# A change to a kernel

A Trainium2 kernel in raw Bass. Each change is traced through the code before it is run; then its result is given, and at the end why.

## The inputs

From the reference program:

~~~python
kernel_name = 'mk_conv_seq_d4_conv_nchw512_r2_6983b7'
~~~

The reference program's inputs, by name, type and shape:

~~~text
x: float32 [8, 256, 32, 32]
L0_conv_w_proj: float32 [256, 768]
L0_conv_b_proj: float32 [768]
L0_conv_w_out: float32 [256, 256]
L0_conv_b_out: float32 [256]
L1_conv_gn_w: float32 [256]
L1_conv_gn_b: float32 [256]
L1_conv_wq: float32 [256, 256]
L1_conv_bq: float32 [256]
L1_conv_wk: float32 [256, 256]
L1_conv_bk: float32 [256]
L1_conv_wv: float32 [256, 256]
L1_conv_bv: float32 [256]
L1_conv_wo: float32 [256, 256]
L1_conv_bo: float32 [256]
L2_conv_f_w: float32 [256, 256]
L2_conv_f_b: float32 [256]
L2_conv_g_w: float32 [256, 256]
L2_conv_g_b: float32 [256]
L2_conv_h_w: float32 [256, 256]
L2_conv_h_b: float32 [256]
L2_conv_o_w: float32 [256, 256]
L2_conv_o_b: float32 [256]
L3_conv_w_qk: float32 [256, 256]
L3_conv_b_qk: float32 [256]
L3_conv_w_v: float32 [256, 256]
L3_conv_b_v: float32 [256]
L3_conv_mix_weight: float32 [2, 32]
L3_conv_w_out: float32 [256, 256]
L3_conv_bn_weight: float32 [256]
L3_conv_bn_bias: float32 [256]
~~~

## The kernel

This version passes the check below. Parts that the changes do not touch are left out, as marked.

~~~python
from contextlib import ExitStack
import concourse.bass as bass
from concourse import mybir
F32 = mybir.dt.float32
F32R = mybir.dt.float32r
ALU = mybir.AluOpType
ACT = mybir.ActivationFunctionType
X = mybir.AxisListType.X
P = 128
B = 8
C = 256
N = 1024
CT = C // P
NT = N // P
HALF = N // 2
HEADS = 8
D = C // HEADS
G = P // D
NG = HEADS // G
IMAX = 96
NMAX = 2 * NT
K0 = IMAX + NMAX
HT = NT // 2
SEG = D // HT
UNITS = [(g, half) for g in range(NG) for half in range(2)]
SUMMED = 6
POOL_BOTH = (1, 2, 4)
DEPTH = 4
SLOTS = 3
WIN = 16
POOLED = 16
N2 = POOLED * POOLED
def adder(g, half, jt, pair):
    if jt == 0 or jt >= SUMMED:
        return None
    if (g, half) == UNITS[-1]:
        return "vector"
    return "pool" if pair == 0 or jt in POOL_BOTH else "vector"
def next_unit(g, half):
    k = UNITS.index((g, half)) + 1
    return UNITS[k] if k < len(UNITS) else None
# ... lines 42 to 47 stand in the diff
    return g, h, HT * half + t
def tensor_steps():
    s = [("qk0", t, g) for g in range(NG) for t in range(2)]
    for k in range(G * HT):
        s += [("v0", k // 3 - 1)] if k in (3, 6, 9, 12) else []
        s += [("s0", *rows_of(UNITS[0], k))]
# ... lines 54 to 62 stand in the diff
        s += [("pv0", *u, NT - 1), ("m0", *next_unit(*u)), ("den0", *u)] if next_unit(*u) else (
            [("den0", *u), ("pv0", *u, NT - 1)])
    s += [("ex0", *UNITS[-1]), ("out0", 1)]
    for layer in (1, 2):
# ... lines 67 to 74 left out
        s += [("pv", layer, NT - 2)]
        s += [("den", layer, 1), ("pv", layer, NT - 1)]
    s += [("kt", 0), ("kt", 1), ("qv",), ("mt",), ("g",), ("smt", 0), ("smt", 1), ("z", 0), ("z", 1)]
    return s
def scalar_steps():
# ... lines 80 to 88 stand in the diff
        s += [("std", layer)] + [("norm_hi", layer, k, ct) for k in range(2) for ct in range(CT)]
        s += [("qk_hi", layer, t, ct) for t in range(2) for ct in range(CT)]
        s += [("v_hi", 1, 0)] if layer == 1 else []
# ... lines 92 to 98 left out
    s += [("kt_exp", 0), ("x_hi", 0), ("x_hi", 1), ("kt_exp", 1), ("mix_exp",), ("smt_hi", 0), ("g_hi", 0), ("g_hi", 1)]
    s += [("smt_hi", 1), ("z_kept", 0), ("z_kept", 1)]
    return s
# ... lines 102 to 108 stand in the diff
            s += [("rec0", *last), ("rows0", *last)] if last and jt == 0 else []
            s += [("res", *last)] if last and jt == 2 else []
            s += [("x1", 0, ct) for ct in range(CT)] if u == UNITS[-1] and jt == 5 else []
# ... lines 112 to 121 stand in the diff
    for layer in (1, 2):
        s += [("mv", layer, 0), ("mv", layer, 1)]
        s += [("gn_dev",), ("gn",)] if layer == 1 else []
# ... lines 125 to 147 left out
    s += [("win_sum", 1), ("win_rec", 1), ("sm", 1)]
    s += [("mix", k) for k in range(4)] + [("mix_sum",), ("mix_rec",), ("mix_pi",)]
    s += [("smt_lo", 0), ("g_lo", 0), ("g_lo", 1), ("smt_lo", 1)]
# ... lines 151 to 158 stand in the diff
    def __init__(self, names):
        assert len(set(names)) == len(names)
        self.names, self.count, self.place = names, len(names), {n: k + 1 for k, n in enumerate(names)}
    def at(self, b, *name):
        return (b + 1) * self.count + self.place[name]
    def before(self, b, *name):
        return b * self.count + self.place[name]
    def start(self):
        self.todo = list(self.names)
# ... lines 168 to 178 stand in the diff
        "qk": ("vector", "qk_lo", *rest), "s": ("vector", "max", *rest), "v": ("vector", "v_lo", *rest),
# ... lines 180 to 186 stand in the diff
                    L3_bn_w, L3_bn_b, out):
# ... lines 188 to 201 stand in the diff
    w3f_dram = nc.dram_tensor("w3f_scratch", (P, CT, 2 * C), F32, kind="Internal").ap()
    wo3_dram = nc.dram_tensor("wo3_scratch", (P, CT, C), F32, kind="Internal").ap()
    x3_dram = nc.dram_tensor("x3_scratch", (B, P, CT, N), F32, kind="Internal").ap()
    with ExitStack() as ctx:
# ... lines 206 to 234 left out
        mask8 = sb("mask8", [NMAX, NT])
# ... lines 236 to 244 left out
        raw = sb("raw", [P, N])
# ... lines 246 to 254 left out
        side, rows0, fin_side = shared["side"], shared["rows0"], shared["fin_side"]
# ... lines 256 to 259 left out
        stage, p0, qk_r, fin_qk = (shared[n] for n in ("stage", "p0", "qk_r", "fin_qk"))
# ... lines 261 to 272 left out
        fin_rest, stack = shared["fin_rest"], shared["stack"]
        fin = [(v[:, 0], v[:, 1]) for v in (fin_side, fin_qk[:, 1], fin_split, fin_qk[:, 0],
                                            fin_rest[:, 0], fin_rest[:, 1], fin_rest[:, 2])]
        fin.append((zbuf[:], act[:]))
# ... lines 277 to 284 stand in the diff
        maxima = small[:, 0:G * NT]
        negmax = small[:, 32:32 + G * NMAX].rearrange("p (h s t) -> p h s t", h=G, s=2)
        stats = small[:, 96:120].rearrange("p (t k s) -> p t k s", t=CT, k=2)
        mv = small[:, 120:124].rearrange("p (t s) -> p t s", t=CT)
        mh = sb("mh", [P, G, NT], F32R)
# ... lines 290 to 295 left out
        weights_in = [sem(f"weights_in{k}") for k in range(13)]; vectors_in = sem("vectors_in"); consts_made = sem("consts_made")
        setup_tensor = sem("setup_tensor"); setup_scalar = sem("setup_scalar"); setup_vector = sem("setup_vector")
        tensor_done = sem("tensor_done"); scalar_done = sem("scalar_done")
        vector_done = sem("vector_done"); pool_done = sem("pool_done")
        w3_kept = sem("w3_kept"); w3_back = sem("w3_back")
        x_loaded = sem("x_loaded"); act_loaded = sem("act_loaded")
        stacked = [[sem(f"stacked{g}{h}") for h in range(G)] for g in range(NG)]
# ... lines 303 to 307 left out
        U = CT * C
# ... lines 309 to 311 left out
        def _(sp):
            sp.dma_start(stage[:, 0:3 * U].rearrange("p (t n) -> p t n", t=CT),
                         L0_w_proj.rearrange("(t p) n -> p t n", p=P)).then_inc(weights_in[0], 16)
# ... lines 315 to 386 left out
        def _(pool):
# ... lines 388 to 413 left out
            pe.memset(win_r[:, 0:1], 1.0).then_inc(pool_done, gps.count)
            with pool.Fori(0, B) as b:
                gps.start()
                for u in UNITS:
                    for jt in range(1, SUMMED):
# ... lines 419 to 425 stand in the diff
                                if adder(*u, jt - 1, pair) == "pool":
                                    pool.wait_ge(pool_done, gps.at(b, "add0", *u, jt - 1, pair))
                                else:
                                    pool.wait_ge(vector_done, vector.at(b, "add0", *u, jt - 1, pair))
                            total = acc0[:, u[1], pair, :]
# ... lines 431 to 436 stand in the diff
                for k in range(10):
                    half, part = divmod(k, 5)
                    if part == 0:
                        pool.wait_ge(vector_done, vector.at(b, "x", 2, half, 1))
                        y = slice(half * POOLED, (half + 1) * POOLED)
                        rows = slice(half * POOLED // 2, (half + 1) * POOLED // 2)
                        below = slice(max(rows.start, 1), rows.stop)
                        above = slice(below.start - 1, below.stop - 1)
                    if k:
                        pool.wait_ge(pool_done, gps.at(b, "pool", k - 1, CT - 1))
                    for ct in range(CT):
# ... lines 448 to 454 left out
                        pe.tensor_tensor(o, i0, i1, op).then_inc(pool_done, gps.one("pool", k, ct))
# ... lines 456 to 458 left out
                pe.tensor_tensor(w, w, win_r[:, 0:w4].rearrange("p (w a) -> p w a", a=1).broadcast_to((P, w4, WIN)),
                                 ALU.mult).then_inc(pool_done, gps.one("sm", 0))
                assert not gps.todo
        @block.scalar
        def _(act_e):
            sc = nc.scalar
# ... lines 465 to 471 stand in the diff
                for s in range(3):
                    sc.activation(w0h[:, ct, s, :].rearrange("p (h d) -> p h d", h=HEADS), w0[:, ct, s], ID
                                  ).then_inc(setup_scalar, 1)
            act_e.wait_ge(weights_in[1], 16)
            sc.activation(wo0h[:].rearrange("p t n -> p (t n)"), stage[:, 3 * U:4 * U], ID).then_inc(setup_scalar, 1)
            act_e.wait_ge(consts_made, 16)
            sc.activation(ones_r[:], ones[:], ID).then_inc(setup_scalar, 1)
            sc.activation(max_in[:], raw[:], ID).then_inc(setup_scalar, 1)
            flat = lambda w: w[:].rearrange("p t n -> p (t n)")
            for k, dst in enumerate((flat(wqk[1, "q", "h"]), flat(wqk[1, "k", "h"]), acc0[:, 0, 0, 0:U],
                                     flat(wqk[2, "q", "h"]), flat(wqk[2, "k", "h"]), acc0[:, 0, 1, 0:U],
                                     flat(w3h), None, flat(wo3))):
                act_e.wait_ge(setup_tensor, k + 1)
                src = tile[k % SLOTS][:, 0:U]
                src3 = src.rearrange("p (t n) -> p t n", t=CT)
                if k == 7:
                    sc.activation(w3f[:, :, C:], src3, ID).then_inc(setup_scalar, 1)
                else:
                    sc.activation(dst, src, ID).then_inc(setup_scalar, 1)
                if k == 6:
                    sc.activation(w3f[:, :, 0:C], src3, ID).then_inc(setup_scalar, 1)
            for k in range(2):
                act_e.wait_ge(setup_tensor, 10 + k)
                sc.activation(flat(wqk[1 + k, "v", "h"]), tile[k][:, 0:U], ID).then_inc(setup_scalar, 1)
            act_e.wait_ge(vectors_in, 16 * NVEC)
            sc.activation(b3_parts[:], b3row[:, 0:C], ID).then_inc(setup_scalar, 1)
            act_e.wait_ge(x_loaded, 16)
            act_e.wait_ge(setup_tensor, 12)
            for ct in range(CT):
                sc.activation(xh[:, ct, :], x_in[:, ct, :], ID).then_inc(setup_scalar, 1)
            sc.activation(pairs[:, 46:47], ones[:, 0:1], ID).then_inc(scalar_done, scalar.count)
            with act_e.Fori(0, B) as b:
                scalar.start()
                def qk0_hi(t, g):
                    sc.activation(qk_r[:, t, 0, g, :], tile_wait(b, "qk0", t, g), ID, bias=col(("bq0", "bk0")[t], g)
# ... lines 507 to 510 left out
                act_e.wait_ge(vector_done, vector.before(b, "x_lo", 1))
                for k in range(4):
                    sc.activation(v0[:, 2 * k:2 * k + 2, :].rearrange("p t n -> p (t n)"), tile_wait(b, "v0", k)[:, 0:HALF],
                                  ID).then_inc(scalar_done, scalar.one("v0_kept", k))
                def summed(u, jt, pair):
                    if jt >= SUMMED:
                        act_e.wait_ge(tensor_done, tensor.at(b, "den0", *u))
                    elif adder(*u, max(jt, 1), pair) == "pool":
# ... lines 519 to 551 stand in the diff
                res_hi(*UNITS[-1])
                for layer in (1, 2):
                    act_e.wait_ge(vector_done, vector.at(b, "var", layer))
                    sc.activation(y2, veps, ACT.Sqrt).then_inc(scalar_done, scalar.one("std", layer))
                    act_e.wait_ge(vector_done, vector.at(b, "shift", layer))
# ... lines 557 to 561 left out
                    for t in range(2):
                        for ct in range(CT):
                            sc.activation(qk_r[:, t, 0, ct, :], tile_wait(b, "qk", layer, t, ct), ID,
                                          bias=col(f"b{'qk'[t]}{layer}", ct)
                                          ).then_inc(scalar_done, scalar.one("qk_hi", layer, t, ct))
                    def v_hi(l, k):
                        sc.activation(vh[:, 4 * k:4 * k + 4, :].rearrange("p t n -> p (t n)"),
                                      tile_wait(b, "v", l, k), ID).then_inc(scalar_done, scalar.one("v_hi", l, k))
                    def feat_hi(k):
                        dst = side[:, 0] if layer == 1 else xh
                        for ct in range(CT):
                            act_e.wait_ge(vector_done, vector.at(b, "x", layer, k, ct))
# ... lines 574 to 579 left out
                    sc.activation(pairs[:, 46:47], ones[:, 0:1], ACT.Exp).then_inc(scalar_done, scalar.one("exp_table", layer))
                    def pv_out(half):
                        act_e.wait_ge(tensor_done, tensor.at(b, "pv", layer, 4 * half + 3))
                        if half:
                            act_e.wait_ge(vector_done, vector.at(b, "x", layer, 0, 1))
                        sc.activation(raw[:], pv[:], ID).then_inc(scalar_done, scalar.one("pv_out", layer, half))
                    scale = float(C) ** -0.5 if layer == 1 else 1.0
                    for n in range(NT):
                        if n >= 2:
                            act_e.wait_ge(tensor_done, tensor.at(b, "pv", layer, n - 2))
# ... lines 590 to 593 left out
                        scores = tile_wait(b, "st", layer, n)
# ... lines 595 to 630 left out
            act_e.wait_ge(bn_steps, 3)
            sc.activation(y2, veps, ACT.Sqrt).then_inc(bn_steps, 1)
            act_e.wait_ge(bn_steps, 11)
            for b in FIN_ORDER:
                if b < B - 1:
                    act_e.wait_ge(bn_in[b], 32)
                z = fin[b][0]
                for ct in range(CT):
                    sc.activation(z[:, ct, :], z[:, ct, :], ID, bias=col("bnshift", ct),
                                  scale=col("bnscale", ct)).then_inc(bn_scaled, 1)
        @block.vector
        def _(dve):
            ve = nc.vector
            TT, STT, TS = ve.tensor_tensor, ve.scalar_tensor_tensor, ve.tensor_scalar
# ... lines 645 to 648 left out
            for ct in range(CT):
                for s in range(3):
                    v = lambda w: w[:, ct, s, :].rearrange("p (h d) -> p h d", h=HEADS)
                    TT(v(w0l), w0[:, ct, s], f(v(w0h)), ALU.subtract).then_inc(setup_vector, 1)
            TT(flat(wo0l), stage[:, 3 * U:4 * U], f(flat(wo0h)), ALU.subtract).then_inc(setup_vector, 1)
            for k, hi, lo in ((0, wqk[1, "q", "h"], wqk[1, "q", "l"]), (1, wqk[1, "k", "h"], wqk[1, "k", "l"]),
# ... lines 655 to 657 left out
                TT(flat(lo), tile[k % SLOTS][:, 0:U], f(flat(hi)), ALU.subtract).then_inc(setup_vector, 1)
            for k in range(2):
                dve.wait_ge(setup_scalar, 20 + k)
                TT(flat(wqk[1 + k, "v", "l"]), tile[k][:, 0:U], f(flat(wqk[1 + k, "v", "h"])), ALU.subtract
                   ).then_inc(setup_vector, 1)
            dve.wait_ge(setup_tensor, 12)
# ... lines 664 to 669 stand in the diff
                    TS(v(dst), v(heads_mask), mixcol[:, src:src + 1], None, ALU.mult).then_inc(setup_vector, 1)
            TT(gn_rest[:], ident[:], gn_avg[:], ALU.subtract).then_inc(setup_vector, 1)
# ... lines 672 to 684 stand in the diff
                TT(xl[:, ct, :], x_in[:, ct, :], f(xh[:, ct, :]), ALU.subtract).then_inc(setup_vector, 1)
            ve.memset(small[:], 0.0)
            ve.memset(pairs[:, 47:48], 1.0).then_inc(vector_done, vector.count)
            with dve.Fori(0, B) as b:
                vector.start()
                def own(*step):
                    dve.wait_ge(vector_done, vector.at(b, *step))
                def tile_wait(*name):
                    dve.wait_ge(tensor_done, tensor.at(b, *name))
                    return tile[slot(*name)]
                def scalar_wait(*step):
                    dve.wait_ge(scalar_done, scalar.at(b, *step))
                def qk0_lo(t, g):
                    scalar_wait("qk0_hi", t, g)
                    STT(qk_r[:, t, 1, g, :], tile[slot("qk0", t, g)][:], col(("bq0", "bk0")[t], g),
                        f(qk_r[:, t, 0, g, :]), ALU.add, ALU.subtract).then_inc(vector_done, vector.one("qk0_lo", t, g))
                def max0(g, h, it):
                    t = tile_wait("s0", g, h, it)
                    ve.tensor_reduce(maxima[:, h * NT + it:h * NT + it + 1], t[:], X, ALU.max
                                     ).then_inc(vector_done, vector.one("max0", g, h, it))
                def negate(key, heads, ts, last):
# ... lines 706 to 708 left out
                    TS(hi, m3, -1.0, None, ALU.mult).then_inc(vector_done, vector.one("neg_hi", *key))
                    own("neg_hi", *key)
                    ve.tensor_copy(negmax[:, 0:heads, 0, ts], f(hi)).then_inc(vector_done, vector.one("neg_copy", *key))
                    STT(negmax[:, 0:heads, 1, ts], m3, -1.0, f(hi), ALU.mult, ALU.subtract
                        ).then_inc(vector_done, vector.one("neg_lo", *key))
                def spread(dst, src, ts):
                    n = ts.stop - ts.start
                    return TT(dst.rearrange("p (t n) -> p t n", t=n),
# ... lines 717 to 723 stand in the diff
                        if adder(*u, jt - 1, pair) == "vector":
                            own("add0", *u, jt - 1, pair)
                        else:
                            dve.wait_ge(pool_done, gps.at(b, "add0", *u, jt - 1, pair))
                    total = acc0[:, u[1], pair, :]
                    first = p0[:, 0, pair, :] if jt == 1 else total
                    TT(total, first, p0[:, jt % DEPTH, pair, :], ALU.add
                       ).then_inc(vector_done, vector.one("add0", *u, jt, pair))
                def max_rows(g, half):
# ... lines 733 to 739 stand in the diff
                    den = tile_wait("den0", *u)
                    ve.reciprocal(rec0[:], den[:, 0:P]).then_inc(vector_done, vector.one("rec0", *u))
                    own("rec0", *u)
                    TT(rows0[:], rec0[:].rearrange("p (a n) -> p a n", a=1).broadcast_to((P, HT, P)),
                       seg_own[:].rearrange("p (t a) -> p t a", a=1).broadcast_to((P, HT, P)), ALU.mult
                       ).then_inc(vector_done, vector.one("rows0", *u))
                def normalise0(u):
                    scalar_wait("pv0_out", *u)
                    ex = tile_wait("ex0", *u)
                    s = slice(u[1] * HALF, (u[1] + 1) * HALF)
                    TT(raw[:, s], raw[:, s], ex[:, 0:HALF], ALU.mult).then_inc(vector_done, vector.one("res", *u))
# ... lines 751 to 765 stand in the diff
                        ve.bn_stats(stats[:, ct, k, :], act[:, ct, k * HALF:(k + 1) * HALF]
                                    ).then_inc(vector_done, vector.one("stat", layer, k, ct))
                def aggregate(layer):
# ... lines 769 to 772 left out
                for g in range(NG):
                    for t in range(2):
                        if g == 0 and t == 1:
                            dve.wait_ge(z_stored, 16 * b)
                            dve.wait_ge(x3_stored, 16 * b)
                            dve.wait_ge(pool_done, gps.before(b, "pool", 9, CT - 1))
# ... lines 779 to 782 left out
                for u in UNITS:
                    last, following = last_unit(*u), next_unit(*u)
                    for jt in range(NT):
# ... lines 786 to 789 left out
                        if not following and jt == 5:
                            x1(0)
                        for pair in range(2):
                            if following:
# ... lines 794 to 801 stand in the diff
                statistics(1, 0)
                inverse0(UNITS[-1])
                normalise0(UNITS[-1])
                res_lo(*UNITS[-1])
# ... lines 806 to 808 left out
                for layer in (1, 2):
# ... lines 810 to 823 left out
                    if layer == 1:
                        t = tile_wait("gn")
# ... lines 826 to 829 left out
                        TS(veps, t[:, 4:6], 1e-6, None, ALU.add).then_inc(vector_done, vector.one("var", 1))
                        mean = t[:, 0:2]
                    else:
                        TS(veps, mv[:, :, 1], 1e-5, None, ALU.add).then_inc(vector_done, vector.one("var", 2))
# ... lines 834 to 904 left out
                    def add(n):
# ... lines 906 to 909 left out
                        first = p12[:, 0, :] if n % 4 == 1 else acc[:]
# ... lines 911 to 1030 left out
        def _(pe):
            mm = nc.tensor.matmul
            halves = [slice(0, HALF), slice(HALF, N)]
# ... lines 1034 to 1043 left out
            for k in range(9):
                if k >= SLOTS:
                    pe.wait_ge(setup_scalar, 10 + k - SLOTS)
                    pe.wait_ge(setup_vector, (8, 9, 9, 10, 11, 11)[k - SLOTS])
                pe.wait_ge(weights_in[2 + k], 16)
# ... lines 1049 to 1055 left out
            pe.wait_ge(setup_vector, 12)
            pe.wait_ge(vectors_in, 16 * NVEC)
            for k in range(2):
                pe.wait_ge(weights_in[11 + k], 16)
                wv = stage[:, (13 + k) * U:(14 + k) * U].rearrange("p (t n) -> p t n", t=CT)
                wo = acc0[:, 0, k, 0:U].rearrange("p (t n) -> p t n", t=CT)
# ... lines 1062 to 1066 left out
            for k in range(2):
                wo = acc0[:, 0, k, 0:U].rearrange("p (t n) -> p t n", t=CT)
                for ot in range(CT):
# ... lines 1070 to 1075 stand in the diff
            mm(tile[0][:, 0:P], ones[:], ident[:], start=True, stop=True).then_inc(tensor_done, tensor.count)
            with pe.Fori(0, B) as b:
                tensor.start()
                def scalar_wait(*step):
                    pe.wait_ge(scalar_done, scalar.at(b, *step))
# ... lines 1081 to 1089 stand in the diff
                    for s in halves:
                        ins = three(o[:, s], [[w[:, kt_, t, g * P:(g + 1) * P] for kt_ in kts] for w in (w0h, w0l)],
                                    [[v[:, kt_, s] for kt_ in kts] for v in (xh, xl)])
                    ins.then_inc(tensor_done, tensor.one("qk0", t, g))
                def s0(g, h, it):
                    if it == 0 or it == HT:
                        pe.wait_ge(stacked[g][h], 48 * b + 48)
                    o = free("s0", g, h, it)
                    for s in halves:
                        ins = mm(o[:, s], stack[0:IMAX, 0, g, h, it * P:(it + 1) * P], stack[0:IMAX, 1, g, h, s],
                                 start=True, stop=True)
                    ins.then_inc(tensor_done, tensor.one("s0", g, h, it))
                def m0(g, half):
                    vector_wait("neg_lo", g, half)
                    o = free("m0", g, half)
                    for h in range(G):
# ... lines 1106 to 1124 stand in the diff
                        ins = mm(pv[D * h:D * h + D, halves[half]], v0[:, jt, g * P + D * h:g * P + D * h + D],
                                 p0[:, jt % DEPTH, h // 2, halves[h % 2]], start=jt == 0, stop=jt == NT - 1)
                    ins.then_inc(tensor_done, tensor.one("pv0", g, half, jt))
                def den0(g, half):
                    for pair in range(2):
                        if adder(g, half, SUMMED - 1, pair) == "pool":
                            pe.wait_ge(pool_done, gps.at(b, "add0", g, half, SUMMED - 1, pair))
                        else:
                            vector_wait("add0", g, half, SUMMED - 1, pair)
# ... lines 1134 to 1140 stand in the diff
                            for h in range(G):
                                i = (h % 2) * HALF + t * P
                                ins = mm(o[D * h:D * h + D, 0:P], seg, src[:, h // 2, i:i + P],
                                         start=t == 0 and jt == SUMMED - 1, stop=t == HT - 1 and jt == NT - 1)
                    ins.then_inc(tensor_done, tensor.one("den0", g, half))
                def ex0(g, half):
                    o = free("ex0", g, half)
                    vector_wait("rows0", g, half)
                    mm(o[:, 0:HALF], heads_mask[:], rows0[:], start=True, stop=True
                       ).then_inc(tensor_done, tensor.one("ex0", g, half))
                def out0(k):
                    o = free("out0", k)
                    for g, part_w, part in ((0, 0, 0), (0, 1, 0), (0, 0, 1), (1, 0, 0), (1, 1, 0), (1, 0, 1)):
                        if (g, part_w) == (1, 0):
# ... lines 1155 to 1161 stand in the diff
                                     stop=(g, part) == (1, 1))
                    ins.then_inc(tensor_done, tensor.one("out0", k))
                pe.wait_ge(scalar_done, scalar.before(b, "x_hi", CT - 1))
                pe.wait_ge(vector_done, vector.before(b, "x_lo", CT - 1))
# ... lines 1166 to 1175 left out
                for k in range(G * HT):
                    if k in (3, 6, 9, 12):
                        v0_tile(k // 3 - 1)
                    s0(*rows_of(UNITS[0], k))
                m0(*UNITS[0])
# ... lines 1181 to 1190 stand in the diff
                            ex0(*last)
                        if not following and jt == 4:
                            out0(0)
                    if following:
# ... lines 1195 to 1202 left out
                for layer in (1, 2):
                    if layer == 1:
                        vector_wait("mv", 1, 1)
# ... lines 1206 to 1210 left out
                        vector_wait("gn")
                        mm(o[:, 4:6], gn_avg[:], gsq, start=False, stop=True
                           ).then_inc(tensor_done, tensor.one("pv_groups"))
                    def v_tile(k):
                        if layer == 2 and k == 1:
                            vector_wait("feat_lo", 2, 1, CT - 1)
# ... lines 1217 to 1253 left out
                    def scores(n):
# ... lines 1255 to 1265 left out
                    def values(n):
# ... lines 1267 to 1273 left out
                        for q in range(2):
                            j = 2 * jp + q
                            for ct in range(CT):
                                ins = three(pv[:, halves[ct]], [[v[:, j, ct * P:(ct + 1) * P]] for v in (vh, vl)],
                                            [[p[:, n % 2, halves[q]]] for p in (ph, pl)],
                                            first=jp == 0 and q == 0, last=jp == 3 and q == 1)
                        ins.then_inc(tensor_done, tensor.one("pv", layer, n))
# ... lines 1281 to 1384 left out
~~~

## The check

Each version is built for the chip and then run in the instruction-level simulator with its race detector on. The run must end, and the outputs must be finite and agree with the reference within bounds. A version can fail by a data race, a semaphore race, a deadlock, NaN or inf, wrong values, a read of memory that it has not written, or a refusal by the build. The simulator fills memory that was never written with NaN and refuses most reads of bytes that still belong to an earlier tile. The race detector takes semaphore waits and drains, with what follows from them, as order. Queue order serves between TensorE's matmuls and transposes, except in the row-tile case below; on another engine it does not order a compute instruction's write after an earlier compute instruction's read, whatever the distance. It also counts as data races, when nothing orders them, two engines on one PSUM bank and 32-partition quadrant, reads included; two matmuls from different row tiles of one tiling mode into one bank and quadrant; and two Pool instructions in which different Q7 cores both read or both write the same 16 partitions, the cores being counted from each operand's start partition. A wait on an engine's compute instruction covers its earlier compute instructions. Most reads of SBUF or PSUM bytes last written under another tensor's name are refused, padding included.

## Change 1, to the kernel above

~~~diff
--- before.py
+++ after.py
@@ -42,6 +42,17 @@
 def last_unit(g, half):
     k = UNITS.index((g, half))
     return UNITS[k - 1] if k else None
+def score_tiles(g, half):
+    return 2 if (g, half) == UNITS[-1] else G
+def heads_of(g, half, k):
+    n = G // score_tiles(g, half)
+    return range(n * k, n * k + n)
+def exp_of(g, half, jt, pair):
+    return ("exp0", g, half, jt, score_tiles(g, half) // 2 * (pair + 1) - 1)
+def key_tile(g, half):
+    if next_unit(g, half):
+        return ("s0", 0), ("st0", 0), ("st0", 1), ("s0", 1), ("st0", 2), ("st0", 3)
+    return ("st0", 0), ("st0", 1)
 def rows_of(unit, k):
     g, half = unit
     h, t = divmod(k, HT)
@@ -54,9 +65,8 @@
     s += [("m0", 0, 0)]
     for u in UNITS:
         for jt in range(NT):
-            for pair in range(2):
-                s += [("st0", *u, jt, pair)]
-                s += [("s0", *rows_of(next_unit(*u), 2 * jt + pair))] if next_unit(*u) else []
+            for kind, k in key_tile(*u):
+                s += [("st0", *u, jt, k)] if kind == "st0" else [("s0", *rows_of(next_unit(*u), 2 * jt + k))]
             s += [("pv0", *u, jt - 1)] if jt else []
             s += [("ex0", *last_unit(*u))] if last_unit(*u) and jt == 1 else []
             s += [("out0", 0)] if u == UNITS[-1] and jt == 4 else []
@@ -80,9 +90,10 @@
     s = [("qk0_hi", t, g) for g in range(NG) for t in range(2)]
     s += [("v0_kept", k) for k in range(4)]
     for u in UNITS:
+        s += [("pv0_out", *last_unit(*u))] if last_unit(*u) else []
+        s += [("max_cols", *u, t) for t in range(HT)]
         for jt in range(NT):
-            s += [("pv0_out", *last_unit(*u))] if last_unit(*u) and jt == 0 else []
-            s += [("exp0", *u, jt, pair) for pair in range(2)]
+            s += [("exp0", *u, jt, k) for k in range(score_tiles(*u))]
             s += [("res_hi", *last_unit(*u))] if last_unit(*u) and jt == 2 else []
     s += [("pv0_out", *UNITS[-1]), ("res_hi", *UNITS[-1])]
     for layer in (1, 2):
@@ -102,7 +113,7 @@
 def vector_steps():
     s = [("qk0_lo", t, g) for g in range(NG) for t in range(2)]
     s += [("max0", *rows_of(UNITS[0], k)) for k in range(G * HT)]
-    s += [(n, 0, 0) for n in ("neg_hi", "neg_copy", "neg_lo")] + [("max_rows", 0, 0, h) for h in range(G)]
+    s += [(n, 0, 0) for n in ("neg_hi", "neg_copy", "neg_lo")] + [("max_rows", 0, 0, h) for h in range(G // 2)]
     for u in UNITS:
         last, following = last_unit(*u), next_unit(*u)
         for jt in range(NT):
@@ -112,10 +123,9 @@
             for pair in range(2):
                 s += [("max0", *rows_of(following, 2 * jt + pair))] if following else []
                 s += [("add0", *u, jt - 1, pair)] if jt and adder(*u, jt - 1, pair) == "vector" else []
-            s += [("res_lo", *last)] if last and jt == 3 else []
         if following:
             s += [(n, *following) for n in ("neg_hi", "neg_copy", "neg_lo")]
-            s += [("max_rows", *following, h) for h in range(G)]
+            s += [("max_rows", *following, h) for h in range(G // 2)]
     s += [("stat", 1, 0, ct) for ct in range(CT)]
     s += [(n, *UNITS[-1]) for n in ("rec0", "rows0", "res", "res_lo")]
     s += [("x1", 1, ct) for ct in range(CT)] + [("stat", 1, 1, ct) for ct in range(CT)]
@@ -151,8 +161,11 @@
     s += [("z_stat", ct, k) for ct in range(CT) for k in range(2)]
     return s
 def pool_steps():
-    s = [("add0", *u, jt, pair) for u in UNITS for jt in range(NT) for pair in range(2)
-         if adder(*u, jt, pair) == "pool"]
+    s = []
+    for u in UNITS:
+        for jt in range(1, SUMMED):
+            s += [("add0", *u, jt, pair) for pair in range(2) if adder(*u, jt, pair) == "pool"]
+            s += [("res_lo", *last_unit(*u))] if last_unit(*u) and jt == 1 else []
     s += [("pool", k, ct) for k in range(10) for ct in range(CT)] + [("sm", 0)]
     return s
 class Steps:
@@ -168,11 +181,13 @@
     def one(self, *name):
         assert self.todo.pop(0) == name, name
         return 1
-def last_reader(name):
+def last_readers(name):
     kind, rest = name[0], name[1:]
-    return {
+    if kind == "m0":
+        return ("vector", "max_rows", *rest, G // 2 - 1), ("scalar", "max_cols", *rest, HT - 1)
+    return ({
         "qk0": ("vector", "qk0_lo", *rest), "v0": ("scalar", "v0_kept", *rest),
-        "s0": ("vector", "max0", *rest), "m0": ("vector", "max_rows", *rest, G - 1),
+        "s0": ("vector", "max0", *rest),
         "st0": ("scalar", "exp0", *rest), "den0": ("vector", "rec0", *rest),
         "ex0": ("vector", "res", *rest), "out0": ("vector", "x1", *rest, CT - 1),
         "gn": ("vector", "offset", 1),
@@ -180,7 +195,7 @@
         "m": ("vector", "max_in", *rest), "st": ("scalar", "exp" if rest[-1:] != (NT - 1,) else "exp_hi", *rest), "den": ("vector", "out", *rest),
         "kt": ("vector", "kt_sub", *rest), "qv": ("vector", "qv_in"), "mt": ("vector", "kbar"),
         "g": ("vector", "g_lo", CT - 1), "smt": ("vector", "smt_lo", *rest), "z": ("scalar", "z_kept", *rest),
-    }[kind]
+    }[kind],)
 def conv_seq_kernel(nc, x, L0_w_proj, L0_b_proj, L0_w_out, L0_b_out, L1_gn_w, L1_gn_b, L1_wq, L1_bq,
                     L1_wk, L1_bk, L1_wv, L1_bv, L1_wo, L1_bo, L2_f_w, L2_f_b, L2_g_w, L2_g_b, L2_h_w,
                     L2_h_b, L2_o_w, L2_o_b, L3_w_qk, L3_b_qk, L3_w_v, L3_b_v, L3_mix, L3_w_out,
@@ -188,14 +203,42 @@
     tensor, scalar, vector, gps = (Steps(f()) for f in (tensor_steps, scalar_steps, vector_steps, pool_steps))
     tiles = [n for n in tensor.names if not n[0].startswith("pv")]
     place = {n: k for k, n in enumerate(tiles)}
+    home, rings = {}, {"whole": 0, "rows": 0, "scores": 0}
+    for n in tiles:
+        kind, unit, looped = n[0], n[1:3], False
+        if kind in ("st0", "den0"):
+            looped = unit != UNITS[-1]
+        elif kind == "s0":
+            looped = n[3] // HT + n[1] > 0
+        elif kind == "m0":
+            looped = unit != UNITS[0]
+        elif kind == "ex0":
+            looped = next_unit(*unit) not in (None, UNITS[-1])
+        ring = ("scores" if kind == "st0" else "rows") if looped else "whole"
+        if ring == "scores":
+            home[n] = ((2, 0), (2, 1), (3, 1 - n[2]))[rings[ring] % 3]
+        else:
+            home[n] = (rings[ring] % (2 if ring == "rows" else SLOTS), None)
+        rings[ring] += 1
     def slot(*name):
-        return place[name] % SLOTS
-    def leaver(b, *name):
-        k = place[name]
-        former = tiles[k - SLOTS] if k >= SLOTS else [n for n in tiles if slot(*n) == k][-1]
-        engine, *step = last_reader(former)
-        steps = {"scalar": scalar, "vector": vector}[engine]
-        return engine, (steps.at if k >= SLOTS else steps.before)(b, *step)
+        assert home[name][1] is None
+        return home[name][0]
+    def banks(name):
+        k, half = home[name]
+        return [(k, q) for q in range(2) if half in (None, q)]
+    def leavers(b, *name):
+        k, found = place[name], {}
+        for bank in banks(name):
+            users = [n for n in tiles[k + 1:] + tiles[:k] if bank in banks(n)]
+            if bank[0] == SLOTS:
+                users = [n for n in tiles[:k] if bank in banks(n) and n[1:3] == name[1:3]]
+            for engine, *step in last_readers(users[-1]) if users else ():
+                steps = {"scalar": scalar, "vector": vector}[engine]
+                now = place[users[-1]] < k
+                found[engine] = max(found.get(engine, (False, 0, None)), (now, steps.place[tuple(step)], tuple(step)))
+        return [(engine, ({"scalar": scalar, "vector": vector}[engine].at if now
+                          else {"scalar": scalar, "vector": vector}[engine].before)(b, *step))
+                for engine, (now, _, step) in found.items()]
     x_v = x.rearrange("b (t p) h w -> b p t (h w)", p=P)
     out_v = out.rearrange("b (t p) h w -> b p t (h w)", p=P)
     z_dram = nc.dram_tensor("z_scratch", (B, P, CT, N), F32, kind="Internal").ap()
@@ -277,8 +320,12 @@
         FIN_ORDER = [B - 1, *range(B - 1)]
         tile = [ctx.enter_context(nc.psum_tensor(f"tile{k}", [P, N], F32)) for k in range(SLOTS)]
         pv = ctx.enter_context(nc.psum_tensor("pv", [P, N], F32))
+        def where(*name):
+            k, half = home[name]
+            t = (*tile, pv)[k]
+            return t[:] if half is None else t[:, half * HALF:(half + 1) * HALF]
         names = ["bq0", "bk0", "bv0", "bo0", "gnw", "gnb", "bq1", "bk1", "bv1", "bo1", "bq2", "bk2",
-                 "bv2", "bo2", "b3", "bnw", "bnb", "bvo1", "bvo2", "scale", "shift", "bnscale", "bnshift"]
+                 "bv2", "bo2", "b3", "bnw", "bnb", "bvo0", "bvo1", "bvo2", "scale", "shift", "bnscale", "bnshift"]
         def col(name, ct=None):
             k = 2 * names.index(name)
             return cols[:, k:k + 2] if ct is None else cols[:, k + ct:k + ct + 1]
@@ -419,7 +466,7 @@
                         for pair in range(2):
                             if adder(*u, jt, pair) != "pool":
                                 continue
-                            pool.wait_ge(scalar_done, scalar.at(b, "exp0", *u, jt, pair))
+                            pool.wait_ge(scalar_done, scalar.at(b, *exp_of(*u, jt, pair)))
                             if u[0] == 1 and jt == 1:
                                 pool.wait_ge(tensor_done, tensor.at(b, "den0", 0, u[1]))
                             if jt > 1:
@@ -431,6 +478,12 @@
                             first = p0[:, 0, pair, :] if jt == 1 else total
                             pe.tensor_tensor(total, first, p0[:, jt % DEPTH, pair, :], ALU.add
                                              ).then_inc(pool_done, gps.one("add0", *u, jt, pair))
+                        if jt == 1 and last_unit(*u):
+                            g, half = last_unit(*u)
+                            cols_ = slice(half * HALF, (half + 1) * HALF)
+                            pool.wait_ge(scalar_done, scalar.at(b, "res_hi", g, half))
+                            pe.tensor_tensor(side[:, 1, g, cols_], raw[:, cols_], side[:, 0, g, cols_].bitcast(F32),
+                                             ALU.subtract).then_inc(pool_done, gps.one("res_lo", g, half))
                 a5 = act[:].rearrange("p t (y c s) -> p t y c s", y=2 * POOLED, s=2)
                 r5 = row_sum[:].rearrange("p t (y s) c -> p t y s c", s=2)
                 x4 = xp[:].rearrange("p t (y c) -> p t y c", y=POOLED)
@@ -465,7 +518,7 @@
             ID = ACT.Identity
             def tile_wait(b, *name):
                 act_e.wait_ge(tensor_done, tensor.at(b, *name))
-                return tile[slot(*name)][:]
+                return where(*name)
             act_e.wait_ge(weights_in[0], 16)
             w0 = stage[:, 0:3 * U].rearrange("p (t h s d) -> p t s h d", t=CT, h=HEADS, s=3)
             for ct in range(CT):
@@ -519,33 +572,43 @@
                         act_e.wait_ge(pool_done, gps.at(b, "add0", *u, max(jt, 1), pair))
                     else:
                         act_e.wait_ge(vector_done, vector.at(b, "add0", *u, max(jt, 1), pair))
-                def exp0(u, jt, pair):
+                def exp0(u, jt, k):
                     former = (u, jt - DEPTH) if jt >= DEPTH else (last_unit(*u), jt + NT - DEPTH)
-                    if former[0]:
+                    heads = heads_of(*u, k)
+                    pair = heads[0] // 2
+                    if former[0] and heads[0] % 2 == 0:
                         act_e.wait_ge(tensor_done, tensor.at(b, "pv0", *former[0], former[1]))
                         summed(*former, pair)
-                    sc.activation(p0[:, jt % DEPTH, pair, :], tile_wait(b, "st0", *u, jt, pair), ACT.Exp,
-                                  scale=float(D) ** -0.5).then_inc(scalar_done, scalar.one("exp0", *u, jt, pair))
+                    first = heads[0] % 2 * HALF
+                    sc.activation(p0[:, jt % DEPTH, pair, first:first + len(heads) * HALF], tile_wait(b, "st0", *u, jt, k),
+                                  ACT.Exp, scale=float(D) ** -0.5).then_inc(scalar_done, scalar.one("exp0", *u, jt, k))
+                def max_cols(g, half):
+                    m = tile_wait(b, "m0", g, half)[0:NMAX, G // 2 * P:G * P].rearrange("p (h n) -> p h n", n=P)
+                    for t in range(HT):
+                        it = HT * half + t
+                        sc.activation(stack[IMAX:K0, 0, g, G // 2:G, it * P:(it + 1) * P], m, ID, scale=mask8[:, it:it + 1]
+                                      ).then_inc(scalar_done, scalar.one("max_cols", g, half, t))
                 def pv0_out(g, half):
                     act_e.wait_ge(tensor_done, tensor.at(b, "pv0", g, half, NT - 1))
                     if g == 1:
-                        act_e.wait_ge(vector_done, vector.at(b, "res_lo", 0, half))
+                        act_e.wait_ge(pool_done, gps.at(b, "res_lo", 0, half))
                     s = slice(half * HALF, (half + 1) * HALF)
                     sc.activation(raw[:, s], pv[:, s], ID).then_inc(scalar_done, scalar.one("pv0_out", g, half))
                 def res_hi(g, half):
                     act_e.wait_ge(vector_done, vector.at(b, "res", g, half))
                     s = slice(half * HALF, (half + 1) * HALF)
-                    sc.activation(side[:, 0, g, s], raw[:, s], ID, bias=col("bv0", g)
+                    sc.activation(side[:, 0, g, s], raw[:, s], ID
                                   ).then_inc(scalar_done, scalar.one("res_hi", g, half))
                 for s in stacked[0] + stacked[1]:
                     act_e.wait_ge(s, 48 * b + 48)
                 for u in UNITS:
                     last = last_unit(*u)
+                    if last:
+                        pv0_out(*last)
+                    max_cols(*u)
                     for jt in range(NT):
-                        if last and jt == 0:
-                            pv0_out(*last)
-                        for pair in range(2):
-                            exp0(u, jt, pair)
+                        for k in range(score_tiles(*u)):
+                            exp0(u, jt, k)
                         if last and jt == 2:
                             res_hi(*last)
                 pv0_out(*UNITS[-1])
@@ -664,6 +727,7 @@
             dve.wait_ge(vectors_in, 16 * NVEC)
             for k in range(2):
                 TT(col(f"bvo{k + 1}"), pv[:, 2 * k:2 * k + 2], col(f"bo{k + 1}"), ALU.add).then_inc(setup_vector, 1)
+            TT(col("bvo0"), pv[:, 4:6], col("bo0"), ALU.add).then_inc(setup_vector, 1)
             for m in range(2):
                 for dst, src in ((mix_own, m), (mix_other, 1 - m)):
                     v = lambda w: w[:].rearrange("p (h m e) -> p m h e", h=G, m=2)[:, m]
@@ -672,13 +736,13 @@
             first_rows = ident[:].rearrange("p (h t e) -> p h t e", h=G, e=SEG)[:, :, :, 0]
             TT(seg_own[:], first_rows[:, 0], first_rows[:, 1], ALU.add).then_inc(setup_vector, 1)
             for h in range(2, G):
-                dve.wait_ge(setup_vector, 20 + h)
+                dve.wait_ge(setup_vector, 21 + h)
                 TT(seg_own[:], seg_own[:], first_rows[:, h], ALU.add).then_inc(setup_vector, 1)
             TT(mask8[:], ident[0:NMAX, 0:NT], ident[0:NMAX, NT:NMAX], ALU.add).then_inc(setup_vector, 1)
             dve.wait_ge(setup_scalar, 22)
             TT(tmp[:, 0:C], b3row[:, 0:C], f(b3_parts[:]), ALU.subtract).then_inc(setup_vector, 1)
             TS(acc[:, 0:C], f(b3_parts[:]), ident[:, 0:1], None, ALU.mult).then_inc(setup_vector, 1)
-            dve.wait_ge(setup_vector, 27)
+            dve.wait_ge(setup_vector, 28)
             STT(b3_parts[:], tmp[:, 0:C], ident[:, D:D + 1], acc[:, 0:C], ALU.mult, ALU.add).then_inc(setup_vector, 1)
             for ct in range(CT):
                 dve.wait_ge(setup_scalar, 23 + ct)
@@ -717,7 +781,7 @@
                               src.rearrange("p (a n) -> p a n", a=1).broadcast_to((NMAX, n, P)),
                               mask8[:, ts].rearrange("p (t a) -> p t a", a=1).broadcast_to((NMAX, n, P)), ALU.mult)
                 def add0(u, jt, pair):
-                    scalar_wait("exp0", *u, jt, pair)
+                    scalar_wait(*exp_of(*u, jt, pair))
                     if u[0] == 1 and jt == 1:
                         dve.wait_ge(tensor_done, tensor.at(b, "den0", 0, u[1]))
                     if jt > 1:
@@ -733,7 +797,7 @@
                     ts = slice(half * HT, (half + 1) * HT)
                     negate((g, half), G, ts, ("max0", *rows_of((g, half), G * HT - 1)))
                     t = tile_wait("m0", g, half)
-                    for h in range(G):
+                    for h in range(G // 2):
                         spread(stack[IMAX:K0, 0, g, h, half * HALF:(half + 1) * HALF], t[0:NMAX, h * P:(h + 1) * P], ts
                                ).then_inc(vector_done, vector.one("max_rows", g, half, h))
                 def inverse0(u):
@@ -751,15 +815,15 @@
                 def res_lo(g, half):
                     scalar_wait("res_hi", g, half)
                     s = slice(half * HALF, (half + 1) * HALF)
-                    STT(side[:, 1, g, s], raw[:, s], col("bv0", g), f(side[:, 0, g, s]), ALU.add, ALU.subtract
-                        ).then_inc(vector_done, vector.one("res_lo", g, half))
+                    TT(side[:, 1, g, s], raw[:, s], f(side[:, 0, g, s]), ALU.subtract
+                       ).then_inc(vector_done, vector.one("res_lo", g, half))
                 def x1(k):
                     if k == 0:
                         dve.wait_ge(act_loaded, 16 * b + 16)
                     t = tile_wait("out0", k)
                     for ct in range(CT):
                         a = act[:, ct, k * HALF:(k + 1) * HALF]
-                        STT(a, t[:, ct * HALF:(ct + 1) * HALF], col("bo0", ct), a, ALU.add, ALU.add
+                        STT(a, t[:, ct * HALF:(ct + 1) * HALF], col("bvo0", ct), a, ALU.add, ALU.add
                             ).then_inc(vector_done, vector.one("x1", k, ct))
                 def statistics(layer, k):
                     for ct in range(CT):
@@ -794,8 +858,6 @@
                                 max0(*rows_of(following, 2 * jt + pair))
                             if jt and adder(*u, jt - 1, pair) == "vector":
                                 add0(u, jt - 1, pair)
-                        if last and jt == 3:
-                            res_lo(*last)
                     if following:
                         max_rows(*following)
                 own("x1", 0, CT - 1)
@@ -1070,6 +1132,12 @@
                     for et in range(CT):
                         ins = mm(pv[:, 2 * k + ot:2 * k + ot + 1], wo[:, et, ot * P:(ot + 1) * P],
                                  col(f"bv{k + 1}", et), start=et == 0, stop=et == CT - 1)
+            pe.wait_ge(weights_in[1], 16)
+            wo = stage[:, 3 * U:4 * U].rearrange("p (t n) -> p t n", t=CT)
+            for ot in range(CT):
+                for et in range(CT):
+                    ins = mm(pv[:, 4 + ot:5 + ot], wo[:, et, ot * P:(ot + 1) * P], col("bv0", et),
+                             start=et == 0, stop=et == CT - 1)
             ins.then_inc(setup_tensor, 1)
             pe.wait_ge(scalar_done, scalar.count)
             pe.wait_ge(vector_done, vector.count)
@@ -1081,9 +1149,9 @@
                 def vector_wait(*step):
                     pe.wait_ge(vector_done, vector.at(b, *step))
                 def free(*name):
-                    engine, count = leaver(b, *name)
-                    pe.wait_ge(scalar_done if engine == "scalar" else vector_done, count)
-                    return tile[slot(*name)]
+                    for engine, count in leavers(b, *name):
+                        pe.wait_ge(scalar_done if engine == "scalar" else vector_done, count)
+                    return where(*name)
                 kts = range(CT)
                 def qk0(t, g):
                     o = free("qk0", t, g)
@@ -1106,19 +1174,22 @@
                         ins = nc.tensor.transpose(o[0:NMAX, h * P:(h + 1) * P],
                                                   negmax[:, h].rearrange("p s t -> p (s t)"), ident[:])
                     ins.then_inc(tensor_done, tensor.one("m0", g, half))
-                def st0(g, half, jt, pair):
-                    if g == 0 and half == 0 and jt == 0 and pair == 0:
+                def st0(g, half, jt, k):
+                    if g == 0 and half == 0 and jt == 0 and k == 0:
                         pe.wait_ge(key_ones_in, 16 * b + 16)
-                    o = free("st0", g, half, jt, pair)
-                    for k in range(2):
-                        h = 2 * pair + k
-                        if jt == 0:
+                    if home["st0", g, half, jt, k][0] == SLOTS and jt == 0 and last_unit(g, half):
+                        scalar_wait("pv0_out", *last_unit(g, half))
+                    o = free("st0", g, half, jt, k)
+                    for q, h in enumerate(heads_of(g, half, k)):
+                        if jt == 0 and h < G // 2:
                             vector_wait("max_rows", g, half, h)
-                        ins = mm(o[:, halves[k]], stack[0:K0, 1, g, h, jt * P:(jt + 1) * P],
+                        elif jt == 0 and h == G // 2:
+                            scalar_wait("max_cols", g, half, HT - 1)
+                        ins = mm(o[:, halves[q]], stack[0:K0, 1, g, h, jt * P:(jt + 1) * P],
                                  stack[0:K0, 0, g, h, halves[half]], start=True, stop=True)
-                    ins.then_inc(tensor_done, tensor.one("st0", g, half, jt, pair))
+                    ins.then_inc(tensor_done, tensor.one("st0", g, half, jt, k))
                 def pv0(g, half, jt):
-                    scalar_wait("exp0", g, half, jt, 1)
+                    scalar_wait(*exp_of(g, half, jt, 1))
                     if jt == 0 and g == 1:
                         scalar_wait("pv0_out", 0, half)
                     for h in range(G):
@@ -1134,7 +1205,7 @@
                     o = free("den0", g, half)
                     for jt in range(SUMMED - 1, NT):
                         if jt >= SUMMED:
-                            scalar_wait("exp0", g, half, jt, 1)
+                            scalar_wait(*exp_of(g, half, jt, 1))
                         src = acc0[:, half] if jt < SUMMED else p0[:, jt % DEPTH]
                         for t in range(HT):
                             seg = segment[:, D - SEG - SEG * t:2 * D - SEG - SEG * t]
@@ -1155,7 +1226,10 @@
                             if part == 0:
                                 scalar_wait("res_hi", 1, k)
                             else:
-                                vector_wait("res_lo", 1, k)
+                                if k == 0:
+                                    pe.wait_ge(pool_done, gps.at(b, "res_lo", 1, 0))
+                                else:
+                                    vector_wait("res_lo", 1, k)
                         for ct in range(CT):
                             ins = mm(o[:, halves[ct]], (wo0h, wo0l)[part_w][:, g, ct * P:(ct + 1) * P],
                                      side[:, part, g, halves[k]], start=(g, part_w, part) == (0, 0, 0),
@@ -1181,10 +1255,11 @@
                 for u in UNITS:
                     last, following = last_unit(*u), next_unit(*u)
                     for jt in range(NT):
-                        for pair in range(2):
-                            st0(*u, jt, pair)
-                            if following:
-                                s0(*rows_of(following, 2 * jt + pair))
+                        for kind, k in key_tile(*u):
+                            if kind == "st0":
+                                st0(*u, jt, k)
+                            else:
+                                s0(*rows_of(following, 2 * jt + k))
                         if jt:
                             pv0(*u, jt - 1)
                         if last and jt == 1:
~~~

### Trace

1. Hunks in order.
- `score_tiles`, `heads_of`, `exp_of`, `key_tile`: four one-head score tiles for units 0 to 2, two for the last.
- `tensor_steps`: `st0`/`s0` interleaved by `key_tile`.
- `scalar_steps`: `pv0_out` first, new `max_cols` x4, `exp0` per tile.
- `vector_steps`: `max_rows` cut to heads 0 and 1; looped `res_lo` removed.
- `pool_steps`: `res_lo` added at jt 1.
- `last_readers`: `m0` gets two readers.
- `home`, `banks`, `leavers`: three rings over `tile[0..2]` and `pv`.
- `where`; `names` gains `bvo0`.
- Pool: `exp_of` waits, new `res_lo` (`raw`, `side`).
- Scalar: `exp0`, `max_cols` (`m0` tile, `stack`, `mask8`), `pv0_out` waits on `pool_done`, `res_hi` loses its bias.
- Vector setup: `bvo0` from `pv[:, 4:6]`, `setup_vector` waits raised by 1.
- Vector loop: `add0`, `max_rows`, `res_lo`, `x1` with `bvo0`.
- Tensor: setup matmuls into `pv[:, 4:6]`, `free`, `st0`, `pv0`, `den0`, `out0`, loop order.

2. Step lists. Tensor code and list both walk `key_tile`. Scalar code runs `pv0_out`, `max_cols` t 0 to 3, `exp0`, `res_hi` at jt 2, as listed. Pool runs adds, then `res_lo` at jt 1, as listed. The `todo` asserts hold on the printed lines.

3. `setup_vector` count. 6 (`w0l`) + 1 = 7; the loop with partly unprinted tuple brings 12, matching `pe.wait_ge(setup_vector, 12)`; two v parts 14; `bvo1`, `bvo2` 16; `bvo0` 17; mix 21; `gn_rest` 22; first `seg_own` 23. `21 + h` gives 23 and 24, as needed. Then 25, `mask8` 26, `tmp` 27, `acc` 28, matching the wait on 28.

4. `bvo0`. Do the new `start=True` matmuls spoil columns 0 to 3 of `pv`? The Trainium skill, "PSUM — Partial Sum Buffer", says the first flag clears bits, not data; each group of two finishes before the next begins. `ins.then_inc(setup_tensor, 1)` now sits on the last new matmul, so the vector wait on 12 covers columns 4 and 5. Softmax rows sum to one, so moving `bv0` through `wo` into the output bias keeps the value. `cols` now needs 48 columns; its allocation and loading are left out.

5. Score ring. 32 `st0` tiles per looped unit. Unit (0,0) starts at index 0: (2,0), (2,1), `pv` half 1, (2,0). Unit (0,1) starts at 32 % 3 = 2: k 0 and k 3 land in `pv` half 0. Unit (1,0) starts at 64 % 3 = 1: k 1 lands in `pv` half 1. Each half is 512 fp32, one bank.
Does a score overwrite the previous unit's result in `pv`? `if home[...][0] == SLOTS and jt == 0 and last_unit(g, half): scalar_wait("pv0_out", ...)` fires at the first such tile in both units, so the copy has finished.
Unit (0,0), jt 0, k 2 has no former user in `leavers`. Before its matmul come `vector_wait("max_rows", ...)` at k 0 and `scalar_wait("max_cols", g, half, HT - 1)`, which cover all earlier vector and scalar reads of `pv`.
Does the next unit's `pv0` at jt 0 write a bank still being read by an old `exp0`? `scalar_wait(*exp_of(g, half, jt, 1))` names an exp of the new unit, later on the scalar engine than all old ones. Closed.

6. `exp_of`. With four tiles: 2 * (pair + 1) - 1 = 1 and 3, the second head of each pair. With two tiles: 0 and 1. `exp0` for an odd head skips the waits, but the even head just before it waited for `pv0` and `summed` of the same pair on the same sequencer. `p0` reuse stays ordered.

7. Rows ring, two slots. Sequence at a unit change: `m0`, `den0`, `s0` 0, `s0` 1, `s0` 2, `s0` 3, `ex0`, `s0` 4, `s0` 5. `s0` 0 takes the slot of `m0` and waits for `max_rows` 1 and `max_cols` 3; both need only `m0` and `pv0` 7, already issued. `s0` 1 waits for `rec0`, first on vector at jt 0. `ex0` waits for `max0` 2 and `rows0`. `s0` 5 waits for `res`, first on vector at jt 2, needing `ex0` and `pv0_out`. No cycle appears. `max0` overwrites `maxima` only after an `s0` that follows `m0`, which waited for `neg_lo`.

8. The two readers of the `m0` tile. Writer, unchanged: `transpose(o[0:NMAX, h * P:(h + 1) * P], ...)`, h 0 to 3, so columns 0 to 511, partitions 0 to 15. At 4 bytes that is bytes 0 to 2047: the first bank of the tile, quadrant 0.
Vector: `t[0:NMAX, h * P:(h + 1) * P]` for h 0, 1, columns 0 to 255.
Scalar: `tile_wait(b, "m0", g, half)[0:NMAX, G // 2 * P:G * P]`, columns 256 to 511.
Same bank, same quadrant, two engines. Is one ordered after the other?
Scalar waits before `max_cols(0, 0)`: `stacked`, then `tensor_done` at `m0`. `m0` itself waited for `neg_lo`, which precedes `max_rows` on vector, so it carries no order over `max_rows`. In later units `pv0_out` adds `pv0` 7 and, in unit (1,1), pool `res_lo`, both earlier than `m0`.
Vector waits before `spread`: those in `negate`, then `tile_wait("m0", g, half)`. None names `max_cols`, and no tensor step after `max_cols` is awaited there.
`last_readers` orders only the next writer after both readers. Both engines are released by the same `tensor_done` value. The same skill page states that a ScalarE read and a VectorE read of one bank and quadrant collide even on disjoint columns, and the check counts that as a data race. It arises at b 0, unit (0,0), and in every unit after.

9. `max_cols` otherwise. Input and output are both (16, 2, 128); `scale=mask8[:, it:it + 1]` is a 16-partition pointer, written in setup and covered through `vector_done` and `tensor_done`. It writes `stack[96:112, 0, g, 2:4]`, columns `it * P`; `s0` reads rows 0 to 95 only; `st0` at h 2 waits for t 3. The `stacked` waits precede it. The dtype of `stack` is left out.

10. Pool `res_lo`. All operands are SBUF, starting at partition 0, so the cores match their neighbours `add0`. It waits for `res_hi`, which scalar issues after the jt 2 exps; those need `den0` of the last unit, not a later pool add, so no cycle. Reuse of `raw`: `pv0_out` for g 1 waits `gps.at(b, "res_lo", 0, half)`. `out0(0)` waits for pool `res_lo` (1,0), which covers the three pool steps; `out0(1)` waits for vector `res_lo` (1,1). The later `raw` write in `pv_out` follows tensor steps after `out0`.

11. Weighing. Counts, rings and values close on printed lines. The width of `cols` and the dtype of `stack` and `side` are not printed and carry no verdict. The one fault that follows from the printed code is step 8: unordered ScalarE and VectorE reads of the `m0` bank, quadrant 0, present on every schedule and met in the first unit of the first batch. The forecast is a failure by data race, a PSUM bank conflict.

Verdict before the run: it fails with a data race (chance of passing: 5 in 100).

### Result

The version failed with a data race.

~~~text
PsumBankConflict: PSUM bank conflict (core 0): Activation READ(tile0) and the earlier DVE READ(tile0) both use PSUM bank 0, partitions 0-31, and nothing orders them: the earlier instruction is DVE instruction #58 and engine Activation is only synchronized with DVE instructions through #56.
Prior Instruction I-1935 : DVE TensorTensor out=[dt.float32r@stack_set+1573888:[[16384, 16], [1, 512]]] in=[dt.float32@tile0_set+128:[[1024, 16], [0, 4], [1, 128]], dt.float32@mask8_set:[[8, 16], [1, 4], [0, 128]]] op=AluOpType.mult  update:S[vector_done]++1
Current Instruction I-642 : ACT Activation wait:S[tensor_done]>=R[Activation_tmp_639] out=[dt.float32r@stack_set+1574912:[[16384, 16], [1024, 2], [1, 128]]] in=[dt.float32@tile0_set+256:[[1024, 16], [1, 256]], 0, dt.float32@mask8_set:[[8, 16], [1, 1]], 0] func=ActivationFunctionType.Identity  update:S[scalar_done]++1
~~~

## Trying a fix

Step 8 found this: DVE #58, a `spread` in `max_rows`, and `max_cols` at `tile0_set+256` read bank 0, partitions 0-31; Activation knows DVE only through #56. Moving heads 2 and 3 to the tile's second bank separates the readers without serialising them.

~~~diff
--- before.py
+++ after.py
@@ -584,5 +584,5 @@
                                   ACT.Exp, scale=float(D) ** -0.5).then_inc(scalar_done, scalar.one("exp0", *u, jt, k))
                 def max_cols(g, half):
-                    m = tile_wait(b, "m0", g, half)[0:NMAX, G // 2 * P:G * P].rearrange("p (h n) -> p h n", n=P)
+                    m = tile_wait(b, "m0", g, half)[0:NMAX, HALF:HALF + G // 2 * P].rearrange("p (h n) -> p h n", n=P)
                     for t in range(HT):
                         it = HT * half + t
@@ -1172,5 +1172,6 @@
                     o = free("m0", g, half)
                     for h in range(G):
-                        ins = nc.tensor.transpose(o[0:NMAX, h * P:(h + 1) * P],
+                        first = h // 2 * HALF + h % 2 * P
+                        ins = nc.tensor.transpose(o[0:NMAX, first:first + P],
                                                   negmax[:, h].rearrange("p s t -> p (s t)"), ident[:])
                     ins.then_inc(tensor_done, tensor.one("m0", g, half))
~~~

Heads 0 and 1 stay at columns 0 to 255; heads 2 and 3 go to 512 to 767, the second bank. Each `m0` already owns both banks and `leavers` waits for both banks' readers, so the move needs no new wait and changes no count. The remaining risk is a fault hidden behind this one: the Pool `res_lo` output type, or an ordering among left-out lines. A pass is more likely than not. Chance of passing: 77 in 100.

The patched version passed the check.

The run confirms that the patched version passes in the simulator; it was not run on a chip. The patch cures the fault: ScalarE and VectorE still read the `m0` tile in parallel, now in different banks, and no wait is added. It gives up no part of the change, only the packing of four heads into one bank. The Pool `res_lo`, named as a risk, passed unchanged. No other place to mend shows in the printed lines.

## Why change 1 failed

The Trainium skill, "PSUM — Partial Sum Buffer", gives the rule: two engines may not touch one bank and quadrant unordered, even to read disjoint columns. Before the change VectorE alone read the transposed heads. On a chip, reads that overlap in time raise the collision error, with status 1004, and can return wrong data.

The trace in hindsight. Step 8 decided it, and its finding holds. Step 10 errs in one reason: `out0(0)` waits for Pool `res_lo` (1,0) only before its last tuple, after tuple (0, 0, 1) has read what Pool `res_lo` (0,0) wrote, so that wait does not order this read. The order comes from `pv0_out(1, 0)`, which waits for `res_lo` (0,0) and precedes the `max_cols` and `exp0` steps of unit (1,1) that TensorE awaits earlier.

The message shows the conflict in unit (0,0) only; that it recurs in every unit after rests on the code. Step 8 relied on the partly left-out waits in `negate`, and the message confirms that they did not order the two reads. Step 3 took its count of 12 from a partly left-out tuple, and step 7 relied on partly left-out vector code. The dtype of `stack`, open in step 9, is float32r in the message. The width of `cols` and the Pool `res_lo` stand unchanged in the patched version, which builds and passes in the simulator.

To carry over. When a change splits the reading of one PSUM tile between VectorE and ScalarE, convert each reader's columns into banks (512 fp32 each) and its partitions into quadrants (32 each). If both readers fall on the same quadrant of the same bank, find a wait that orders one reader after the other; a common wait on the producer does not.
